# Layer-0 edge pass: one-instruction one-hot build from a PSUM iota, with the sum-buffer handshake folded into existing semaphores

A Trainium2 kernel in raw Bass, reviewed for correctness before it was run.

## The reference

~~~python
import numpy as np
import jax
import jax.numpy as jnp
def _softmax(x, axis=-1):
    return jax.nn.softmax(x, axis=axis)
def _gelu(x):
    return jax.nn.gelu(x, approximate=True)
def _silu(x):
    return jax.nn.silu(x)
def _sigmoid(x):
    return jax.nn.sigmoid(x)
def _layernorm(x, axis=-1, eps=1e-05):
    m = jnp.mean(x, axis=axis, keepdims=True)
    v = jnp.var(x, axis=axis, keepdims=True)
    return (x - m) / jnp.sqrt(v + eps)
def _scatter_add(tgt, idx, src, axis=0):
    return tgt.at[idx].add(src)
def _segment_sum(src, seg, n):
    return jax.ops.segment_sum(src, seg, n)
kernel_name = 'mk_gnn_preln_d2_gnn_r8_046941'
def setup_inputs(seed: int=0):
    np.random.seed(seed)
    _w = jnp.asarray
    def _rec_inputs():
        import jax
        import jax.numpy as jnp
        _gk = jax.random.key(seed)
        x = -0.0002117 + 1 * jax.random.normal(jax.random.fold_in(_gk, 1), (6250, 256), jnp.float32)
        src = jax.random.randint(jax.random.fold_in(_gk, 2), (100000,), 0, 6250, jnp.int32)
        dst = jax.random.randint(jax.random.fold_in(_gk, 3), (100000,), 0, 6250, jnp.int32)
        _o = jnp.argsort(dst, stable=True)
        src = src[_o]
        dst = dst[_o]
        edge_attr_64 = 0.000279952 + 1.00013 * jax.random.normal(jax.random.fold_in(_gk, 11), (100000, 64), jnp.float32)
        return (x, src, dst, edge_attr_64)
    x, src, dst, edge_attr_64 = _rec_inputs()
    def _L0_gnn_setup():
        import jax, jax.numpy as jnp
        import numpy as np
        N = 12500
        E = 40000
        CIN = 256
        EDIM = 64
        EEMB = 256
        H = 1024
        LN_EPS = 1e-05
        def _ln(x, g, b):
            m = jnp.mean(x, axis=-1, keepdims=True)
            v = jnp.var(x, axis=-1, keepdims=True)
            return (x - m) * jax.lax.rsqrt(v + LN_EPS) * g + b
        key = jax.random.key(seed)
        ks = jax.random.split(key, 16)
        def w(k, i, o):
            return (jax.random.normal(k, (i, o), jnp.float32) / np.sqrt(i)).astype(jnp.float32)
        return {'x': jax.random.normal(ks[0], (N, CIN), jnp.float32), 'edge_index': jax.random.randint(ks[1], (2, E), 0, N, dtype=jnp.int64), 'edge_attr': jax.random.normal(ks[2], (E, EDIM), jnp.float32), 'eps': jnp.float32(0.0), 'ee_w1': w(ks[3], EDIM, EEMB), 'ee_b1': jnp.zeros((EEMB,), jnp.float32), 'ee_w2': w(ks[4], EEMB, CIN), 'ee_b2': jnp.zeros((CIN,), jnp.float32), 'w1': w(ks[5], CIN, H), 'b1': jnp.zeros((H,), jnp.float32), 'g1': jnp.ones((H,), jnp.float32), 'be1': jnp.zeros((H,), jnp.float32), 'w2': w(ks[6], H, H), 'b2': jnp.zeros((H,), jnp.float32), 'g2': jnp.ones((H,), jnp.float32), 'be2': jnp.zeros((H,), jnp.float32), 'w3': w(ks[7], H, CIN), 'b3': jnp.zeros((CIN,), jnp.float32), 'bn_g': jnp.ones((CIN,), jnp.float32), 'bn_b': jnp.zeros((CIN,), jnp.float32)}
    _L0_gnn_all = _L0_gnn_setup()
    _L0_gnn_in = {k: v for k, v in _L0_gnn_all.items() if k in ('eps', 'ee_w1', 'ee_b1', 'ee_w2', 'ee_b2', 'w1', 'b1', 'g1', 'be1', 'w2', 'b2', 'g2', 'be2', 'w3', 'b3', 'bn_g', 'bn_b')}
    del _L0_gnn_all
    def _L1_gnn_setup():
        import jax, jax.numpy as jnp
        import numpy as np
        N = 6250
        E = 100000
        F_IN = 256
        K = 8
        F_OUT = 32
        NEG_SLOPE = 0.2
        key = jax.random.key(seed)
        k1, k2, k3, k4, k5, k6 = jax.random.split(key, 6)
        x = jax.random.normal(k1, (N, F_IN), dtype=jnp.float32)
        edge_index = jax.random.randint(k2, (2, E), 0, N, dtype=jnp.int64)
        W = jax.random.normal(k3, (F_IN, K * F_OUT), dtype=jnp.float32) * (2.0 / (F_IN + K * F_OUT)) ** 0.5
        b = jax.random.uniform(k4, (K * F_OUT,), dtype=jnp.float32)
        a_src = jax.random.normal(k5, (1, K, F_OUT), dtype=jnp.float32) * (2.0 / (K * F_OUT + 1)) ** 0.5
        a_trg = jax.random.normal(k6, (1, K, F_OUT), dtype=jnp.float32) * (2.0 / (K * F_OUT + 1)) ** 0.5
        return {'x': x, 'edge_index': edge_index, 'W': W, 'b': b, 'a_src': a_src, 'a_trg': a_trg}
    _L1_gnn_all = _L1_gnn_setup()
    _L1_gnn_in = {k: v for k, v in _L1_gnn_all.items() if k in ('W', 'b', 'a_src', 'a_trg')}
    del _L1_gnn_all
    return {'x': x, 'src': src, 'dst': dst, 'edge_attr_64': edge_attr_64, 'L0_gnn_eps': _L0_gnn_in['eps'], 'L0_gnn_ee_w1': _L0_gnn_in['ee_w1'], 'L0_gnn_ee_b1': _L0_gnn_in['ee_b1'], 'L0_gnn_ee_w2': _L0_gnn_in['ee_w2'], 'L0_gnn_ee_b2': _L0_gnn_in['ee_b2'], 'L0_gnn_w1': _L0_gnn_in['w1'], 'L0_gnn_b1': _L0_gnn_in['b1'], 'L0_gnn_g1': _L0_gnn_in['g1'], 'L0_gnn_be1': _L0_gnn_in['be1'], 'L0_gnn_w2': _L0_gnn_in['w2'], 'L0_gnn_b2': _L0_gnn_in['b2'], 'L0_gnn_g2': _L0_gnn_in['g2'], 'L0_gnn_be2': _L0_gnn_in['be2'], 'L0_gnn_w3': _L0_gnn_in['w3'], 'L0_gnn_b3': _L0_gnn_in['b3'], 'L0_gnn_bn_g': _L0_gnn_in['bn_g'], 'L0_gnn_bn_b': _L0_gnn_in['bn_b'], 'L1_gnn_W': _L1_gnn_in['W'], 'L1_gnn_b': _L1_gnn_in['b'], 'L1_gnn_a_src': _L1_gnn_in['a_src'], 'L1_gnn_a_trg': _L1_gnn_in['a_trg']}
def reference(x, src, dst, edge_attr_64, L0_gnn_eps, L0_gnn_ee_w1, L0_gnn_ee_b1, L0_gnn_ee_w2, L0_gnn_ee_b2, L0_gnn_w1, L0_gnn_b1, L0_gnn_g1, L0_gnn_be1, L0_gnn_w2, L0_gnn_b2, L0_gnn_g2, L0_gnn_be2, L0_gnn_w3, L0_gnn_b3, L0_gnn_bn_g, L0_gnn_bn_b, L1_gnn_W, L1_gnn_b, L1_gnn_a_src, L1_gnn_a_trg):
    import jax
    import jax.numpy as jnp
    def _L0_gnn_ref(x, edge_index, edge_attr, eps, ee_w1, ee_b1, ee_w2, ee_b2, w1, b1, g1, be1, w2, b2, g2, be2, w3, b3, bn_g, bn_b):
        import jax, jax.numpy as jnp
        import numpy as np
        N = 12500
        E = 40000
        CIN = 256
        EDIM = 64
        EEMB = 256
        H = 1024
        LN_EPS = 1e-05
        def _ln(x, g, b):
            m = jnp.mean(x, axis=-1, keepdims=True)
            v = jnp.var(x, axis=-1, keepdims=True)
            return (x - m) * jax.lax.rsqrt(v + LN_EPS) * g + b
        n = x.shape[0]
        sl = jnp.arange(n, dtype=edge_index.dtype)
        ei = jnp.concatenate([edge_index, jnp.stack([sl, sl], axis=0)], axis=1)
        ea = jnp.concatenate([edge_attr, jnp.zeros((n, edge_attr.shape[1]), edge_attr.dtype)], axis=0)
        src, dst = (ei[0], ei[1])
        e = jax.nn.relu(ea @ ee_w1 + ee_b1) @ ee_w2 + ee_b2
        msg = x[src] + e
        agg = jax.ops.segment_sum(msg, dst, num_segments=n)
        h = (1.0 + eps) * x + agg
        h = jax.nn.relu(_ln(h @ w1 + b1, g1, be1))
        h = jax.nn.relu(_ln(h @ w2 + b2, g2, be2))
        y = h @ w3 + b3
        out = x + y
        out = _ln(out, bn_g, bn_b)
        return jax.nn.relu(out)
    def _L1_gnn_ref(x, edge_index, W, b, a_src, a_trg):
        import jax, jax.numpy as jnp
        import numpy as np
        N = 6250
        E = 100000
        F_IN = 256
        K = 8
        F_OUT = 32
        NEG_SLOPE = 0.2
        n = x.shape[0]
        loops = jnp.arange(n, dtype=edge_index.dtype)
        src = jnp.concatenate([edge_index[0], loops])
        trg = jnp.concatenate([edge_index[1], loops])
        h_prime = (x @ W + b).reshape(n, K, F_OUT)
        h_src = jnp.sum(h_prime * a_src, axis=2)
        h_trg = jnp.sum(h_prime * a_trg, axis=2)
        e = h_src[src] + h_trg[trg]
        e = jax.nn.leaky_relu(e, negative_slope=NEG_SLOPE)
        e = e - jnp.max(e)
        exp_e = jnp.exp(e)
        denom = jax.ops.segment_sum(exp_e, trg, num_segments=n)
        alpha = exp_e / (denom[trg] + 1e-10)
        msg = h_prime[src] * alpha[:, :, None]
        out = jax.ops.segment_sum(msg, trg, num_segments=n)
        return out.reshape(n, K * F_OUT)
    edge_index = jnp.stack([src, dst])
    h = jnp.maximum(_layernorm(x, axis=-1), 0.0)
    x = x + _L0_gnn_ref(h, edge_index, edge_attr_64, L0_gnn_eps, L0_gnn_ee_w1, L0_gnn_ee_b1, L0_gnn_ee_w2, L0_gnn_ee_b2, L0_gnn_w1, L0_gnn_b1, L0_gnn_g1, L0_gnn_be1, L0_gnn_w2, L0_gnn_b2, L0_gnn_g2, L0_gnn_be2, L0_gnn_w3, L0_gnn_b3, L0_gnn_bn_g, L0_gnn_bn_b)
    h = jnp.maximum(_layernorm(x, axis=-1), 0.0)
    x = x + _L1_gnn_ref(h, edge_index, L1_gnn_W, L1_gnn_b, L1_gnn_a_src, L1_gnn_a_trg)
    return x
_drawn_inputs = setup_inputs
def setup_inputs(seed=0):
    import zlib
    import numpy as np
    out = dict(_drawn_inputs(seed))
    spreads = {'L0_gnn_ee_b1': (0.0, 0.322),
     'L0_gnn_ee_b2': (0.0, 0.1),
     'L0_gnn_b1': (0.0, 2.0),
     'L0_gnn_g1': (1.0, 0.2),
     'L0_gnn_be1': (0.0, 0.285),
     'L0_gnn_b2': (0.0, 0.1),
     'L0_gnn_g2': (1.0, 0.2),
     'L0_gnn_be2': (0.0, 0.27),
     'L0_gnn_b3': (0.0, 0.1),
     'L0_gnn_bn_g': (1.0, 0.2),
     'L0_gnn_bn_b': (0.0, 0.1)}
    factors = {'L1_gnn_a_trg': 23.262, 'L1_gnn_a_src': 3.138}
    for name, (base, spread) in spreads.items():
        noise = np.random.default_rng([zlib.crc32(name.encode()), seed]).standard_normal(out[name].shape)
        drawn = base * np.exp(spread * noise) if base else spread * noise
        out[name] = jnp.asarray(drawn.astype(out[name].dtype))
    for name, factor in factors.items():
        out[name] = (out[name] * factor).astype(out[name].dtype)
    return out
~~~

## The kernel before

This version passed the check below.

Parts that the change does not touch are left out, as marked.

~~~python
from contextlib import ExitStack
import concourse.bass as bass
from concourse import mybir
F32, F16, I32, I16 = mybir.dt.float32, mybir.dt.float16, mybir.dt.int32, mybir.dt.int16
BF16 = mybir.dt.bfloat16
ALU = mybir.AluOpType
ACT = mybir.ActivationFunctionType
AX = mybir.AxisListType.X
PE, DVE = mybir.EngineType.PE, mybir.EngineType.DVE
P = 128
N, D, E, ED, H = 6250, 256, 100000, 64, 1024
TN = 125
NT = N // TN
CB = 4
BE = CB * P
RING = 4
NB = -(-E // (BE * RING)) * RING
NBP = NB + RING
NCH = NBP * CB
KH, KD = H // P, D // P
HEADS, HD = 8, 32
TW = D + HEADS
AW = D + 2 * HEADS
LN_EPS = 1e-5
SLOPE = 0.2
GUARD = 1e-10
WS = 64.0
PG = 5
WROWS = KD + KH + KH * D // H
FAR = -1.0e30
CAP = 87.0
def build(nc, t, out):
    with ExitStack() as ctx:
        keep = Memory(nc, ctx)
        dram = {
            "tab0": nc.dram_tensor("tab0_scratch", (N, 2 * D), F16, kind="Internal").ap(),
            "tab1": nc.dram_tensor("tab1_scratch", (N, TW), F32, kind="Internal").ap(),
            "x1": nc.dram_tensor("x1_scratch", (N, D), F32, kind="Internal").ap(),
            "sched": nc.dram_tensor("sched_scratch", (2, NBP + 4), I32, kind="Internal").ap(),
            "spans": nc.dram_tensor("spans_scratch", (NBP + 4, 2), I32, kind="Internal").ap(),
        }
        sb = {"cols_in": keep.sem("cols_in")}
        for name, shape, dt in [
            ("acc", [P, NT, 2 * D], F32),
            ("ident", [P, P], F32), ("iota16", [P, TN], F16),
            ("negbase", [P, NT], F32), ("nodeid", [P, NT], F32),
            ("st", [P, NT, 2 * HEADS], F32),
            ("lneps", [P, 1], F32), ("rstd0", [P, NT], F32), ("nmr0", [P, NT], F32),
# ... lines 49 to 51 left out
        with ExitStack() as first:
# ... lines 53 to 57 left out
            with ExitStack() as edge_mlp:
                for name, shape, dt in [("ewa", [P, D], F16), ("ewb", [ED + 2, D], F16), ("dsts", [P, NCH + CB], F32)]:
                    sb[name] = Memory(nc, edge_mlp).sb(name, shape, dt)
                stale = prepare(nc, t, dram, sb)
# ... lines 62 to 65 left out
class Memory:
    def __init__(self, nc, ctx):
        self.nc, self.ctx, self.sems = nc, ctx, []
    def sb(self, name, shape, dt):
        return self.ctx.enter_context(self.nc.sbuf_tensor(name, shape, dt))
    def ps(self, name, shape, dt=F32):
        return self.ctx.enter_context(self.nc.psum_tensor(name, shape, dt))
    def sem(self, name):
        self.sems.append(self.ctx.enter_context(self.nc.semaphore(name)))
        return self.sems[-1]
def prepare(nc, t, dram, sb):
    with ExitStack() as ctx:
        m = Memory(nc, ctx)
        acc, rstd, nmr = sb["acc"], sb["rstd0"], sb["nmr0"]
        CH = NT // PG
        HALF = 112
# ... lines 82 to 99 left out
        cmp_ = m.sb("cmp_", [half, 4, NT - 1], F32)
        tile = m.sb("tile", [half, 4], F32)
        sched_sb = m.sb("sched_sb", [half, 2, 2], I32)
        spans_sb = m.sb("spans_sb", [half, 2, 2], I32)
# ... lines 104 to 121 left out
        def _(sp):
# ... lines 123 to 131 left out
            for p in range(2):
                line = dram["sched"][p]
                sp.dma_start(line[1:NBP + 1].rearrange("(p j) -> p j", j=2), sched_sb[:, p, :]).then_inc(stored, 16)
                sp.dma_start(line[0:1].unsqueeze(0), sched_sb[0:1, p, 0:1]).then_inc(stored, 16)
            for c in range(CH):
                sp.wait_ge(tb_ready, c + 1)
# ... lines 138 to 143 left out
        def _(pool):
# ... lines 145 to 148 left out
            pool.iota(ithr[:], [[TN, NT - 1]], base=TN, channel_multiplier=0).then_inc(iotas, 1)
            pool.dma_start(sb["dsts"][:], t["dst_cols"]).then_inc(cols_in, 16)
            pool.memset(acc[:, 0:NT // 2, D:2 * D], 0.0)
            pool.wait_ge(ld_small, 16 * 6)
            for c in range(CH):
                pool.wait_ge(norm_ready, c + 1)
                if c >= 2:
                    pool.wait_ge(t_free, c - 1)
                pool.tensor_tensor(ht[:, c % 2], acc[0:TN, tiles(c), 0:D], b2bc[:].unsqueeze(1).broadcast_to([TN, PG, D]),
                                   ALU.add).then_inc(t_ready, 1)
            pool.wait_ge(cols_in, 16)
        @block.scalar
        def _(act):
# ... lines 162 to 181 left out
            act.wait_ge(consts, 1)
            act.activation(acc[:, NT // 2:NT, D:2 * D], sb["lneps"][:].unsqueeze(2).broadcast_to([P, NT - NT // 2, D]), ACT.Copy, scale=0.0)
            for c in range(CH + 2):
                if c >= 2:
# ... lines 186 to 194 left out
        def _(dve):
# ... lines 196 to 201 left out
            dve.wait_ge(iotas, 5)
            settled(dve.tensor_copy(sb["iota16"][:], icol[:, 0:TN]))
            settled(dve.tensor_copy(sb["negbase"][:], ineg[:]))
            settled(dve.tensor_copy(sb["nodeid"][:], inode[:]))
            settled(dve.tensor_copy(thr[:], ithr[:]))
            settled(dve.tensor_scalar(sb["ident"][:], idiag[:], 0.0, None, ALU.is_equal))
            def stats(c):
                dve.wait_ge(ld_x[c], 32)
# ... lines 210 to 224 left out
            def low(c):
                dve.wait_ge(hi_ready, c + 1)
                settled(dve.tensor_tensor(tb[:, c % 2, :, D:2 * D], ht[:, c % 2], tb[:, c % 2, :, 0:D], ALU.subtract))
                dve.sem_inc(tb_ready, 1)
                dve.sem_inc(t_free, 1)
            dve.wait_ge(ld_dst, 16)
            for j in range(2):
                settled(dve.tensor_reduce(ext[:, j:j + 1], drow[:, j, :], AX, ALU.min))
                settled(dve.tensor_reduce(ext[:, 2 + j:3 + j], drow[:, j, :], AX, ALU.max))
            dve.wait_ge(ld_small, 16 * 6)
            settled(dve.tensor_scalar(eps1[:], eps1[:], 1.0, None, ALU.add))
            settled(dve.tensor_copy(sb["ewa"][:], er[:]))
            settled(dve.tensor_copy(ebh[:], ebr[:]))
            settled(dve.tensor_tensor(sb["ewb"][:], ebr[:], ebh[:], ALU.subtract))
            dve.sem_inc(eb_split, 1)
            stats(0)
            coefficients(0)
            settled(dve.tensor_tensor(cmp_[:], ext[:].unsqueeze(2).broadcast_to([half, 4, NT - 1]),
                                      thr[0:half, :].unsqueeze(1).broadcast_to([half, 4, NT - 1]), ALU.is_ge))
            settled(dve.tensor_reduce(tile[:], cmp_[:], AX, ALU.add))
            settled(dve.tensor_copy(sched_sb[:, 0, :], tile[:, 0:2]))
            settled(dve.tensor_scalar(sched_sb[:, 1, :], tile[:, 2:4], 1.0, None, ALU.add))
            dve.tensor_copy(spans_sb[:], sched_sb[:].rearrange("p c j -> p j c")).then_inc(sched_ready, 1)
            for c in range(CH + 2):
                if c >= 2:
                    low(c - 2)
                if 1 <= c < CH:
                    own(c - 1)
                if c + 1 < CH:
                    stats(c + 1)
                    coefficients(c + 1)
            own(CH - 1)
    return range(m.sems[0].num, m.sems[-1].num + 1)
def one_hot16(dve, out, iota16, dsts, negbase, b, tile, passed=None):
    for k in range(CB):
        ins = dve.tensor_scalar(out[:, k, :], iota16[:], dsts[:, bass.ds(CB * (b + 1) + k, 1)],
                                negbase[:, bass.ds(tile, 1)], ALU.subtract, ALU.is_equal)
        if passed is not None and k == 0:
            ins.then_inc(passed, 1)
    return ins
def tiles_of(nc, engine, table, b, n):
    why = "the schedule counts the tile bounds that a dst has passed: 0 to NT - 1, and one more for ends"
    both = []
    for part, least in ((0, 0), (1, 1)):
        _, v = nc.values_load_multi_w_load_instructions(
            table[0:1, part, bass.ds(b + 1, n)], engines=[engine], min_val=least, max_val=NT - 1 + part,
            skip_runtime_bounds_check_because=why)
        both.append(v)
    return list(zip(*both))
def edges0(nc, t, dram, sb):
    with ExitStack() as ctx:
        m = Memory(nc, ctx)
        acc, iota16, negbase, ewa, ewb = sb["acc"], sb["iota16"], sb["negbase"], sb["ewa"], sb["ewb"]
        srcs = sb["srcs"]
        dsts = sb["dsts"]
        DEEP = 6
        FULL, REST = divmod(NB, DEEP)
        table = sb["st"][0:1].rearrange("p t c -> p (t c)")[:, 0:2 * (NBP + 4)].bitcast(I32).rearrange("p (c n) -> p c n", c=2)
        rows = m.sb("rows", [P, DEEP, CB, 2 * D], F16)
        ea = m.sb("ea", [P, 2, BE], F32)
        eab = m.sb("eab", [P, 2, BE], F16)
        eah = m.sb("eah", [ED + 2, 2, BE], F16)
        rh = m.sb("rh", [P, 2, CB, D], F16)
        rl = m.sb("rl", [P, 2, CB, D], F16)
        hot = m.sb("hot", [P, 3, CB, TN], F16)
        w = sb["w"]
        centred = m.sb("centred", [P, H], F32)
        wsum = m.sb("wsum", [P, 1], F32)
        wneg = m.sb("wneg", [P, 1], F32)
        wmean = m.sb("wmean", [P, WROWS], F32)
        TURNS = (NB // RING - 1) // WROWS
        assert 1 + WROWS * TURNS == NB // RING
        mlp_ps = m.ps("mlp_ps", [P, 2, CB, D])
        sum_ps = m.ps("sum_ps", [TN, 3, 2 * D])
        used_ps = m.ps("used_ps", [1, 1])
        ld_tab = m.sem("ld_tab")
        rows_ready = [m.sem(f"rows_ready{s}") for s in range(DEEP)]
        ea_ready = [m.sem(f"ea_ready{s}") for s in range(2)]
        ea_free = m.sem("ea_free")
        ones_ready = m.sem("ones_ready")
        ea_high = m.sem("ea_high")
        ea_split = m.sem("ea_split")
        mlp_done = m.sem("mlp_done")
        r_high = m.sem("r_high")
        r_split = m.sem("r_split")
        r_free = m.sem("r_free")
        rows_free = m.sem("rows_free")
        x_chain = m.sem("x_chain")
        hot_ready = m.sem("hot_ready")
        sum_done = m.sem("sum_done")
        sum_free = m.sem("sum_free")
        xhot_ready = m.sem("xhot_ready")
        xsum_done = m.sem("xsum_done")
        chain_sem = m.sem("e_chain")
        w_loaded, w_taken = m.sem("w_loaded"), m.sem("w_taken")
        wneg_ready, w_centred, w_high, w_split = m.sem("wneg_ready"), m.sem("w_centred"), m.sem("w_high"), m.sem("w_split")
        w_chain = m.sem("w_chain")
        def whole(r):
            return w[:, bass.ds(r, 1)].rearrange("p a q n -> p (a q n)").bitcast(F32)
        def half(r, q):
            return w[:, bass.ds(r, 1), q, :].rearrange("p a n -> p (a n)")
        lines = m.sem("e_lines")
        block = ctx.enter_context(nc.Block())
        @block.sync
        def _(sp):
            sp.dma_start(table[:, :, 0:NBP + 1], dram["sched"][:, 0:NBP + 1].unsqueeze(0)).then_inc(ld_tab, 16)
            def load(b, s):
                eb = t["edge_t"][bass.ds(b, 1)].rearrange("a d e -> (a d) e")
                sp.dma_start(ea[0:ED, s, :], eb).then_inc(ea_ready[s], 16)
                sp.dma_start(ea[ED:P, s, :], eb).then_inc(ea_ready[s], 16)
            def turn(i):
                for u in range(RING):
                    sp.wait_ge(ea_free, 1)
                    sp.sem_inc(ea_free, -1)
                    load(RING * i + u + 1, (u + 1) % 2)
            def load_row(r):
                sp.dma_start(whole(r), t["w_rows"][bass.ds(r, 1)].rearrange("a p n -> (a p) n")).then_inc(w_loaded, 16)
            load(0, 0)
            sp.sem_inc(ea_free, 1)
            load_row(0)
            turn(0)
            with sp.Fori(0, WROWS - 1) as r:
                with sp.Fori(0, TURNS // 2) as k:
                    turn(TURNS * r + k + 1)
# ... lines 349 to 356 left out
        def _(pool):
            pool.memset(eah[ED:ED + 2, :, :], 1.0).then_inc(ones_ready, 1)
            for b in range(NB):
                if b >= DEEP:
                    pool.wait_ge(rows_free, b - DEEP + 1)
                for k in range(CB):
                    c = CB * b + k
                    pool.indirect_dma_start(
                        rows[:, b % DEEP, k, :], None, dram["tab0"],
                        bass.IndirectOffsetOnAxis(ap=srcs[:, c:c + 1], axis=0),
                    ).then_inc(rows_ready[b % DEEP], 16)
        @block.scalar
        def _(act):
# ... lines 370 to 383 left out
            def turn():
                for u in range(RING):
# ... lines 386 to 388 left out
                    act.sem_inc(mlp_done, -1)
                    act.wait_ge(r_free, 1)
                    act.sem_inc(r_free, -1)
                    act.activation(rh[:, s].rearrange("p k d -> p (k d)"), mlp_ps[:, s].rearrange("p k d -> p (k d)"),
                                   ACT.Relu).then_inc(r_high, 1)
            act.sem_inc(r_free, 2)
            act.sem_inc(w_split, 1)
            high_parts(0)
            turn()
            with act.Fori(0, WROWS) as r:
                with act.Fori(0, TURNS):
                    turn()
                row(r)
        @block.tensor
        def _(pe):
            def edge_mlp(s):
                pe.wait_ge(ea_split, 1)
                pe.sem_inc(ea_split, -1)
                pe.sem_inc(ea_free, 1)
                for k in range(CB):
                    e = slice(k * P, (k + 1) * P)
                    pe.matmul(mlp_ps[:, s, k, :], eab[:, s, e], ewa[:], start=True, stop=False)
                    ins = pe.matmul(mlp_ps[:, s, k, :], eah[:, s, e], ewb[:], start=False, stop=True)
                ins.then_inc(mlp_done, 1)
            def sums(out, h, ring, s):
                for k in range(CB):
                    lhs = hot[:, h, k, :]
                    pe.matmul(out[:, 0:D], lhs, rows[:, ring, k, 0:D], start=(k == 0), stop=False, skip_group_check=True)
                    pe.matmul(out[:, 0:D], lhs, rows[:, ring, k, D:2 * D], start=False, stop=False, skip_group_check=True)
                    pe.matmul(out[:, D:2 * D], lhs, rh[:, s, k, :], start=False, stop=False, skip_group_check=True)
                    ins = pe.matmul(out[:, D:2 * D], lhs, rl[:, s, k, :], start=False, stop=(k == CB - 1), skip_group_check=True)
                return ins
            pe.wait_ge(ld_tab, 16)
            pe.wait_ge(ones_ready, 1)
            pe.sem_inc(ones_ready, -1)
            pe.sem_inc(sum_free, 2)
            edge_mlp(0)
            def body(tiles, i, u):
                s = u % 2
                edge_mlp(1 - s)
                lo, end = tiles[u]
                pe.wait_ge(hot_ready, 1)
                pe.sem_inc(hot_ready, -1)
                pe.wait_ge(sum_free, 1)
                pe.sem_inc(sum_free, -1)
                pe.wait_ge(r_split, 1)
                pe.sem_inc(r_split, -1)
                pe.wait_ge(rows_ready[u], 16 * CB * (i + 1))
                sums(sum_ps[:, s, :], s, u, s).then_inc(sum_done, 1)
                with pe.If(end > lo + 1):
                    with pe.Fori(lo + 1, end):
                        pe.wait_ge(xhot_ready, 1)
                        pe.sem_inc(xhot_ready, -1)
                        sums(sum_ps[:, 2, :], 2, u, s).then_inc(xsum_done, 1)
                pe.matmul(used_ps[:], ewa[:, 0:1], ewa[:, 0:1], start=True, stop=True).then_inc(r_free, 1)
                pe.matmul(used_ps[:], ewa[:, 0:1], ewa[:, 0:1], start=True, stop=True).then_inc(rows_free, 1)
            with pe.Fori(0, FULL) as i:
                tiles = tiles_of(nc, PE, table, DEEP * i, DEEP)
                for u in range(DEEP):
                    body(tiles, i, u)
            tiles = tiles_of(nc, PE, table, DEEP * FULL, REST)
            for u in range(REST):
                body(tiles, FULL, u)
        @block.vector
        def _(dve):
            def low_parts(s):
                dve.wait_ge(ea_high, 2)
                dve.sem_inc(ea_high, -2)
                dve.tensor_tensor(eab[ED:P, s, :], ea[ED:P, s, :], eab[ED:P, s, :], ALU.subtract).then_inc(ea_split, 1)
            def add(s, lo):
                dve.wait_ge(chain_sem, 1)
                dve.sem_inc(chain_sem, -1)
                dve.wait_ge(sum_done, 1)
                dve.sem_inc(sum_done, -1)
                a = acc[0:TN, bass.ds(lo, 1), :].rearrange("p a c -> p (a c)")
                dve.tensor_tensor(a, a, sum_ps[:, s, :], ALU.add).then_inc(sum_free, 1)
            def extra_hot(b, x):
                one_hot16(dve, hot[:, 2], iota16, dsts, negbase, b, x).then_inc(xhot_ready, 1)
            def add_extra(x):
                dve.wait_ge(xsum_done, 1)
                dve.sem_inc(xsum_done, -1)
                ax = acc[0:TN, bass.ds(x, 1), :].rearrange("p a c -> p (a c)")
                dve.tensor_tensor(ax, ax, sum_ps[:, 2, :], ALU.add).then_inc(x_chain, 1)
                dve.wait_ge(x_chain, 1)
                dve.sem_inc(x_chain, -1)
            def main_hot(b, s, lo):
                one_hot16(dve, hot[:, s], iota16, dsts, negbase, b, lo, chain_sem).then_inc(hot_ready, 1)
            def low_activations(s):
                dve.wait_ge(r_high, 1)
                dve.sem_inc(r_high, -1)
                dve.scalar_tensor_tensor(out=rl[:, s].rearrange("p k d -> p (k d)"), in0=mlp_ps[:, s].rearrange("p k d -> p (k d)"),
                                         scalar=0.0, in1=rh[:, s].rearrange("p k d -> p (k d)"),
                                         op0=ALU.max, op1=ALU.subtract).then_inc(r_split, 1)
            def advance(b, s, lo, end, following):
                with dve.If(end > lo + 1):
                    extra_hot(b - 1, end - 1)
                    add(1 - s, lo)
                    low_parts(1 - s)
                    low_activations(s)
                    main_hot(b + 1, 1 - s, following)
                    add_extra(end - 1)
                    with dve.If(end > lo + 2):
                        with dve.Fori(lo + 1, end - 1) as x:
                            extra_hot(b - 1, x)
                            add_extra(x)
                with dve.Else():
                    low_parts(1 - s)
                    low_activations(s)
                    add(1 - s, lo)
                    main_hot(b + 1, 1 - s, following)
            dve.memset(wmean[:, 0:KD + KH], -WS / H)
            dve.memset(wmean[:, KD + KH:WROWS], 0.0).then_inc(w_chain, 1)
            dve.wait_ge(w_chain, 1)
            dve.sem_inc(w_chain, -1)
            dve.wait_ge(ld_tab, 16)
            main_hot(0, 0, tiles_of(nc, DVE, table, 0, 1)[0][0])
            dve.wait_ge(chain_sem, 1)
            dve.sem_inc(chain_sem, -1)
            low_parts(0)
            def turn(i):
                tiles = tiles_of(nc, DVE, table, RING * i - 1, RING + 2)
                for u in range(RING):
                    b, s = RING * i + u, u % 2
                    if u or not isinstance(i, int):
                        advance(b, s, *tiles[u], tiles[u + 2][0])
                    else:
                        low_parts(1 - s)
                        low_activations(s)
                        main_hot(b + 1, 1 - s, tiles[u + 2][0])
            def row_mean(r):
                dve.wait_ge(w_loaded, 16)
                dve.sem_inc(w_loaded, -16)
                dve.tensor_reduce(wsum[:], whole(r), AX, ALU.add).then_inc(w_chain, 1)
                dve.wait_ge(w_chain, 1)
                dve.sem_inc(w_chain, -1)
                dve.sem_inc(w_taken, 1)
                dve.tensor_tensor(wneg[:], wsum[:], wmean[:, bass.ds(r, 1)], ALU.mult).then_inc(wneg_ready, 1)
            def row_low(r):
                dve.wait_ge(w_high, 1)
                dve.sem_inc(w_high, -1)
                dve.tensor_tensor(half(r, 1), centred[:], half(r, 0), ALU.subtract).then_inc(w_split, 1)
            turn(0)
            for _ in range(4):
                dve.sem_inc(lines, 1)
            with dve.Fori(0, WROWS) as r:
                row_mean(r)
                with dve.Fori(0, TURNS) as k:
                    turn(TURNS * r + k + 1)
                row_low(r)
            lo, end = tiles_of(nc, DVE, table, NB - 1, 1)[0]
            add((NB - 1) % 2, lo)
# ... lines 540 to 544 left out
def nodes(nc, t, dram, sb, stale):
    with ExitStack() as ctx:
# ... lines 547 to 585 left out
        rrow = m.sb("rrow", [TN, 2], F32)
        z_ps = [m.ps(f"z{j}_ps", [P, 2, 512]) for j in (1, 2)]
        tv_ps = m.ps("tv_ps", [P, 3, TN])
        hv_ps = m.ps("hv_ps", [P, 3, TN])
        y_ps = m.ps("y_ps", [P, D])
        gp_ps = m.ps("gp_ps", [P, 512])
        t_ps, h_ps, v_ps = tv_ps[:, 0:KD, :], hv_ps[:, 0:KD, :], [hv_ps[:, KD, :], tv_ps[:, KD, :]]
        g_ps = gp_ps[:, 0:KD * TN].rearrange("p (k n) -> p k n", n=TN)
# ... lines 594 to 629 left out
        def one(ap, i):
            return ap[bass.ds(i, 1)].rearrange("a p c -> (a p) c")
        def bodies(eng, body):
            first, last = 4, NT - 2
# ... lines 634 to 640 left out
        def has(i, back, ahead=0):
            return not isinstance(i, int) or 0 <= i + ahead - back < NT
        block = ctx.enter_context(nc.Block())
        @block.sync
# ... lines 645 to 666 left out
        def _(pool):
            def turnable(i, p):
                pool.tensor_copy(ur[:, p, :], acc[0:TN, bass.ds(i, 1), :].rearrange("p a c -> p (a c)")).then_inc(ur_ready, 1)
            turnable(0, 0)
            turnable(1, 1)
# ... lines 672 to 683 left out
            def body(i, p):
# ... lines 685 to 689 left out
                if has(i, 0):
                    pool.tensor_copy(acc[0:TN, bass.ds(i, 1), 0:TW].rearrange("p a c -> p (a c)"), zero[0:TN, :].broadcast_to([TN, TW]))
                if has(i, 0):
                    folded(0)
# ... lines 694 to 709 left out
        def _(pe):
            def turn(i, p):
# ... lines 712 to 715 left out
                ins.then_inc(t_done, 1)
            def products(out, hi, lo, whi, wlo, n, ks=None, rows=False):
                for k in ks or range(n):
                    for q, (x_, w_) in enumerate(((hi, whi), (lo, whi), (hi, wlo))):
                        lhs, rhs = (x_(k), w_(k)) if rows else (w_(k), x_(k))
                        ins = pe.matmul(out, lhs, rhs, start=(k == 0 and q == 0), stop=(k == n - 1 and q == 2))
                return ins
            def hidden(j, half, outputs, n, hi, lo, whi, wlo):
# ... lines 724 to 736 left out
            def output(ks):
                return products(y_ps[0:TN, 0:D], lambda k: ah[1][:, 0, k, :], lambda k: al[1][:, 0, k, :],
                                lambda k: w3(k, 0), lambda k: w3(k, 1), KH, ks, rows=True)
            def variance(j):
                pe.wait_ge(ssq_ready[j], 1)
                pe.sem_inc(ssq_ready[j], -1)
                pe.matmul(v_ps[j], ones[:], ssq[j], start=True, stop=True).then_inc(var_done[j], 1)
            pe.sem_inc(y_free, 1)
            pe.sem_inc(p_free, 1)
            FIRST = 3
# ... lines 747 to 757 left out
            def bias_sums():
                pe.wait_ge(ld_cols, 16)
                pe.wait_ge(ones_ready, 1)
                pe.matmul(y_ps[:, 0:KH], ones[:], cols["b1"][:], start=True, stop=True)
                pe.matmul(y_ps[:, KH:2 * KH], ones[:], cols["b2"][:], start=True, stop=True).then_inc(csum_done, 1)
            def scores():
                pe.wait_ge(ld_att, 32)
# ... lines 765 to 835 left out
        def _(act):
# ... lines 837 to 861 left out
            def squares():
# ... lines 863 to 866 left out
                act.activation(a[0][:], z[0][:], ACT.Square).then_inc(sq_ready[0], 1)
            def activated(j, g, be, between=None):
                act.wait_ge(zn_ready[j], 1)
                act.sem_inc(zn_ready[j], -1)
# ... lines 871 to 886 left out
            def body(i, p):
# ... lines 888 to 912 left out
                if has(i, 2):
                    act.wait_ge(hx_ready[p], 16)
                    act.sem_inc(hx_ready[p], -16)
                    act.activation(hx[:, p, 0, :], hx[:, p, 1, :], ACT.Relu, bias=sb["nmr0"][0:TN, bass.ds(i - 2, 1)],
                                   scale=sb["rstd0"][0:TN, bass.ds(i - 2, 1)]).then_inc(h0_ready, 1)
                if has(i, 1):
                    biased(1, "b2", 1)
# ... lines 920 to 924 left out
        def _(dve):
# ... lines 926 to 962 left out
            def squares():
                dve.wait_ge(z2_ready, 1)
                dve.sem_inc(z2_ready, -1)
                dve.tensor_tensor(a[1][:], z[1][:], z[1][:], ALU.mult).then_inc(sq_ready[1], 1)
            def scaled(j, read=None):
                dve.wait_ge(sd_ready[j], 1)
                dve.sem_inc(sd_ready[j], -1)
# ... lines 970 to 973 left out
                dve.sem_inc(chain_sem, -1)
                dve.tensor_tensor(z[j][:], z[j][:], rstd[j][:].unsqueeze(1).broadcast_to([P, KH, TN]), ALU.mult).then_inc(zn_ready[j], 1)
            def low(j, slot):
                dve.wait_ge(ah_ready[j], 1)
                dve.sem_inc(ah_ready[j], -1)
                dve.tensor_tensor(al[j][:, slot], a[j][:], ah[j][:, slot], ALU.subtract).then_inc(chain_sem, 1)
                dve.wait_ge(chain_sem, 1)
                dve.sem_inc(chain_sem, -1)
# ... lines 982 to 999 left out
            def low_h():
                dve.wait_ge(hh_ready, 1)
                dve.sem_inc(hh_ready, -1)
                dve.scalar_tensor_tensor(out=hl[:], in0=h_ps, scalar=1.0 / WS, in1=hh[:],
                                         op0=ALU.mult, op1=ALU.subtract).then_inc(h_split, 1)
            low_h()
            score_parts()
            def body(i, p):
# ... lines 1008 to 1062 left out
                if has(i, 4):
                    dve.tensor_copy(sb["st"][0:TN, bass.ds(i - 4, 1), :].rearrange("p a c -> p (a c)"), prow[:, D:AW]).then_inc(st_kept, 1)
                if isinstance(i, int) and i == 0:
                    scores_kept()
            bodies(dve, body)
def split3(dve, chain_sem, x, parts, rest):
    dve.tensor_copy(parts[0], x).then_inc(chain_sem, 1)
    dve.wait_ge(chain_sem, 1)
    dve.sem_inc(chain_sem, -1)
    dve.tensor_tensor(rest, x, parts[0], ALU.subtract).then_inc(chain_sem, 1)
    dve.wait_ge(chain_sem, 1)
    dve.sem_inc(chain_sem, -1)
    dve.tensor_copy(parts[1], rest).then_inc(chain_sem, 1)
    dve.wait_ge(chain_sem, 1)
    dve.sem_inc(chain_sem, -1)
    dve.tensor_tensor(parts[2], rest, parts[1], ALU.subtract).then_inc(chain_sem, 1)
    dve.wait_ge(chain_sem, 1)
    dve.sem_inc(chain_sem, -1)
# ... lines 1081 to 1089 left out
def edges1(nc, t, dram, sb, keep):
# ... lines 1091 to 1094 left out
    with ExitStack() as ctx:
# ... lines 1096 to 1098 left out
        KT = TN + 1
        TC = 2 * HEADS
        PAIR = RING // 2
        DEEP = 2 * RING
# ... lines 1103 to 1153 left out
        LAST = NB // RING - 1
# ... lines 1155 to 1174 left out
        def _(sp):
            dst_rows = t["dst_flat"].rearrange("(b r e) -> b (r e)", r=PAIR, e=BE)
            def load(pair, h):
                sp.dma_start(dstb[:, h * PAIR:(h + 1) * PAIR, :].rearrange("p r e -> p (r e)"),
                             dst_rows[bass.ds(pair, 1)].broadcast_to([P, PAIR * BE])).then_inc(dstb_ready[h], 16)
            load(0, 0)
            sp.dma_start(table[:, 0:NBP + 1, :], dram["spans"][0:NBP + 1, :].unsqueeze(0)).then_inc(ld_tab, 16)
            load(1, 1)
            x1_v, fits = dram["x1"].rearrange("(t p) c -> p t c", p=TN), 2 * D - TW
            tab_v = dram["tab1"].rearrange("(t p) c -> p t c", p=TN)
            def load_x1(tiles):
                sp.dma_start(acc[0:TN, tiles, TW:2 * D], x1_v[:, tiles, 0:fits]).then_inc(ld_x1, 16)
                sp.dma_start(x1_tail[:, tiles, :], x1_v[:, tiles, fits:D]).then_inc(ld_x1, 16)
            def load_self(tile):
                sp.dma_start(hs[:], tab_v[:, bass.ds(tile, 1), 0:D].rearrange("p a c -> p (a c)")).then_inc(hs_ready, 16)
            load_self(NT - 1)
            load_x1(slice(LAST + 1, NT))
# ... lines 1192 to 1205 left out
        def _(pool):
            for b in range(NB):
                if b == 1:
                    pool.dma_start(dsts[:], t["dst_cols"]).then_inc(ld_dst, 16)
                if b >= DEEP:
                    pool.wait_ge(rows_free, b - DEEP + 1)
                for k in range(CB):
                    c = CB * b + k
# ... lines 1214 to 1218 left out
        def _(act):
            act.activation(tiny[:], sb["lneps"][0:1, :], ACT.Exp)
            def exponents(s, row):
                act.activation(feat[:, row, :, D:TW], d[:, s], ACT.Exp)
                act.activation(p_ps[:], d[:, s], ACT.Exp).then_inc(p_ready, 1)
            def scaled(tile, heads):
                for h in heads:
                    f = slice(h * HD, (h + 1) * HD)
# ... lines 1227 to 1253 left out
        def _(pe):
            def targets(out, h, tile, first):
                for k in range(CB):
                    lhs = hot_t[0:KT, h, k * P:(k + 1) * P]
# ... lines 1258 to 1271 left out
            def other_sums(row, lo, end):
                with pe.If(end > lo + 1):
                    with pe.Fori(lo + 1, end):
                        pe.wait_ge(xhot_ready, 1)
                        pe.sem_inc(xhot_ready, -1)
                        sums(sum_ps[2], RING, row).then_inc(xsum_done, 1)
            def prepared(s, row, lo, end):
                targets(ht_ps[s], row, lo, True)
                other_targets(ht_ps[s], lo, end)
                pe.matmul(used_ps[:], ident[:, 0:1], ident[:, 0:1], start=True, stop=True).then_inc(ht_done, 1)
            pe.wait_ge(smax_in, 1)
            pe.sem_inc(smax_in, -1)
            pe.transpose(sum_ps[0][0:HEADS, 0:TN], part[:], ident[0:TN, 0:TN]).then_inc(smax_turned, 1)
            pe.wait_ge(diag_ready, 1)
            pe.sem_inc(diag_ready, -1)
            pe.matmul(sum_ps[1][:, 0:HEADS], ones[:, 0:TN], diag[:], start=True, stop=True).then_inc(smax_done, 1)
            pe.wait_ge(ld_tab, 16)
            pe.wait_ge(trg_ready, 1)
# ... lines 1290 to 1298 left out
            def body_of(spans):
                def body(i, u):
# ... lines 1301 to 1303 left out
                    await_(pe, feat_ready, i, u)
                    sums(sum_ps[s], u, u).then_inc(sum_done, 1)
                    if has(i, u, 3):
                        await_(pe, hot_t_ready, i, u)
# ... lines 1308 to 1322 left out
        def _(dve):
# ... lines 1324 to 1327 left out
            def slot_of(slot):
                return rows[:, bass.ds(slot, 1)].rearrange("p a k c -> p (a k) c")
            def node_hot(slot, row, tile):
                return dve.tensor_scalar(hot_t[0:KT, slot, :], dstb[0:KT, row, :], nid[0:KT, bass.ds(tile, 1)], None, ALU.is_equal)
            def first_hot(row, lo):
# ... lines 1333 to 1346 left out
            def weighted(u, slot):
                p = p_ps[:].unsqueeze(3).broadcast_to([P, CB, HEADS, HD])
                return dve.tensor_tensor(feat[:, u, :, 0:D].rearrange("p k (h f) -> p k h f", h=HEADS),
                                         slot_of(slot)[:, :, 0:D].rearrange("p k (h f) -> p k h f", h=HEADS), p, ALU.mult)
            def add(slot, tile):
                a = acc[0:TN, bass.ds(tile, 1), 0:TW].rearrange("p a c -> p (a c)")
                return dve.tensor_tensor(a, a, sum_ps[slot][:], ALU.add)
            def add_self(tile):
                dve.wait_ge(hs_scaled, 1)
                dve.sem_inc(hs_scaled, -1)
                a = acc[0:TN, bass.ds(tile, 1), 0:D].rearrange("p a c -> p (a c)")
                dve.tensor_tensor(a, a, hs[:], ALU.add).then_inc(hs_free, 1)
            def edge_hot(slot, b, tile):
                at = dsts[:, bass.ds(CB * (b + 1), CB)].unsqueeze(2).broadcast_to([P, CB, TN])
                return dve.scalar_tensor_tensor(out=hot[:, slot], in0=at, scalar=negbase[:, bass.ds(tile, 1)],
                                                in1=iota_ps[:].unsqueeze(1).broadcast_to([P, CB, TN]),
                                                op0=ALU.add, op1=ALU.is_equal)
            def extra_hot(b, x):
                edge_hot(RING, b, x).then_inc(xhot_ready, 1)
            def add_extra(x):
                dve.wait_ge(xsum_done, 1)
# ... lines 1368 to 1417 left out
            def body_of(spans, half):
                def body(i, u):
# ... lines 1420 to 1422 left out
                    def usual():
# ... lines 1424 to 1441 left out
                        if has(i, u, 1):
                            await_(dve, e_ready, i, u, 1, 2)
                            shifted(following, 1 - s).then_inc(d_ready, 1)
                            edge_hot(following, b + 1, spans[u + 2][0]).then_inc(rows_free, 1)
                        if u == RING - 2:
                            dve.tensor_tensor(maxima[:], maxima[:], e[:], ALU.max).then_inc(max_read, 1)
# ... lines 1448 to 1500 left out
def finish(nc, t, dram, sb, maxima, selfmax, ctrg, x1_tail, out):
    with ExitStack() as ctx:
# ... lines 1503 to 1510 left out
        FB = 5
# ... lines 1512 to 1515 left out
        ON_ACT = (3, 6, 9)
# ... lines 1517 to 1521 left out
        HALF = 112
# ... lines 1523 to 1545 left out
        def _(pe):
# ... lines 1547 to 1550 left out
            pe.sem_inc(mrow_ready, -1)
            pe.matmul(top_ps[:], ones[:], mrow[:], start=True, stop=True).then_inc(top_done, 1)
        @block.vector
        def _(dve):
# ... lines 1555 to 1587 left out
_PLAIN = ["x", "L0_gnn_eps", "L0_gnn_ee_w1", "L0_gnn_ee_b1", "L0_gnn_ee_w2", "L0_gnn_ee_b2", "L1_gnn_W"]
_COLS = ["L0_gnn_b1", "L0_gnn_g1", "L0_gnn_be1", "L0_gnn_b2", "L0_gnn_g2", "L0_gnn_be2",
         "L1_gnn_a_src", "L1_gnn_a_trg", "L1_gnn_b", "L0_gnn_ee_b1"]
_ROWS = ["L0_gnn_b3", "L0_gnn_bn_g", "L0_gnn_bn_b", "L1_gnn_b"]
def kernel(**inputs):
# ... lines 1593 to 1612 left out
    t = {n: nc.dram_tensor(n, v.shape, mybir.dt.from_np(v.dtype), kind="ExternalInput").ap() for n, v in a.items()}
    out = nc.dram_tensor("out", (N, D), F32, kind="ExternalOutput").ap()
# ... lines 1615 to 1618 left out
~~~

## The change

The change replaces the four `tensor_scalar` instructions of `one_hot16` with a single `scalar_tensor_tensor` over all CB chunks. It compares `dst + negbase` with an fp32 iota kept in PSUM, so that the Vector instruction has only one SBUF tensor input. All eight PSUM banks are already in use, so the iota shares a tensor with the 1x1 dummy output `used_ps`. The `sum_free` semaphore goes away because `hot_ready` already follows the add that frees the sum buffer, and `chain_sem` is now raised by the add itself.

~~~diff
--- before.py
+++ after.py
@@ -254,15 +254,13 @@
                     stats(c + 1)
                     coefficients(c + 1)
             own(CH - 1)
     return range(m.sems[0].num, m.sems[-1].num + 1)
-def one_hot16(dve, out, iota16, dsts, negbase, b, tile, passed=None):
-    for k in range(CB):
-        ins = dve.tensor_scalar(out[:, k, :], iota16[:], dsts[:, bass.ds(CB * (b + 1) + k, 1)],
-                                negbase[:, bass.ds(tile, 1)], ALU.subtract, ALU.is_equal)
-        if passed is not None and k == 0:
-            ins.then_inc(passed, 1)
-    return ins
+def one_hot16(dve, out, iota_ps, dsts, negbase, b, tile):
+    at = dsts[:, bass.ds(CB * (b + 1), CB)].unsqueeze(2).broadcast_to([P, CB, TN])
+    return dve.scalar_tensor_tensor(out=out, in0=at, scalar=negbase[:, bass.ds(tile, 1)],
+                                    in1=iota_ps.unsqueeze(1).broadcast_to([P, CB, TN]),
+                                    op0=ALU.add, op1=ALU.is_equal)
 def tiles_of(nc, engine, table, b, n):
     why = "the schedule counts the tile bounds that a dst has passed: 0 to NT - 1, and one more for ends"
     both = []
     for part, least in ((0, 0), (1, 1)):
@@ -295,9 +293,10 @@
         TURNS = (NB // RING - 1) // WROWS
         assert 1 + WROWS * TURNS == NB // RING
         mlp_ps = m.ps("mlp_ps", [P, 2, CB, D])
         sum_ps = m.ps("sum_ps", [TN, 3, 2 * D])
-        used_ps = m.ps("used_ps", [1, 1])
+        used_iota_ps = m.ps("used_iota_ps", [P, TN + 1])
+        iota_ps, used_ps = used_iota_ps[:, 0:TN], used_iota_ps[0:1, TN:TN + 1]
         ld_tab = m.sem("ld_tab")
         rows_ready = [m.sem(f"rows_ready{s}") for s in range(DEEP)]
         ea_ready = [m.sem(f"ea_ready{s}") for s in range(2)]
         ea_free = m.sem("ea_free")
@@ -311,9 +310,8 @@
         rows_free = m.sem("rows_free")
         x_chain = m.sem("x_chain")
         hot_ready = m.sem("hot_ready")
         sum_done = m.sem("sum_done")
-        sum_free = m.sem("sum_free")
         xhot_ready = m.sem("xhot_ready")
         xsum_done = m.sem("xsum_done")
         chain_sem = m.sem("e_chain")
         w_loaded, w_taken = m.sem("w_loaded"), m.sem("w_taken")
@@ -420,18 +418,15 @@
                 return ins
             pe.wait_ge(ld_tab, 16)
             pe.wait_ge(ones_ready, 1)
             pe.sem_inc(ones_ready, -1)
-            pe.sem_inc(sum_free, 2)
             edge_mlp(0)
             def body(tiles, i, u):
                 s = u % 2
                 edge_mlp(1 - s)
                 lo, end = tiles[u]
                 pe.wait_ge(hot_ready, 1)
                 pe.sem_inc(hot_ready, -1)
-                pe.wait_ge(sum_free, 1)
-                pe.sem_inc(sum_free, -1)
                 pe.wait_ge(r_split, 1)
                 pe.sem_inc(r_split, -1)
                 pe.wait_ge(rows_ready[u], 16 * CB * (i + 1))
                 sums(sum_ps[:, s, :], s, u, s).then_inc(sum_done, 1)
@@ -439,10 +434,10 @@
                     with pe.Fori(lo + 1, end):
                         pe.wait_ge(xhot_ready, 1)
                         pe.sem_inc(xhot_ready, -1)
                         sums(sum_ps[:, 2, :], 2, u, s).then_inc(xsum_done, 1)
-                pe.matmul(used_ps[:], ewa[:, 0:1], ewa[:, 0:1], start=True, stop=True).then_inc(r_free, 1)
-                pe.matmul(used_ps[:], ewa[:, 0:1], ewa[:, 0:1], start=True, stop=True).then_inc(rows_free, 1)
+                pe.matmul(used_ps, ewa[:, 0:1], ewa[:, 0:1], start=True, stop=True).then_inc(r_free, 1)
+                pe.matmul(used_ps, ewa[:, 0:1], ewa[:, 0:1], start=True, stop=True).then_inc(rows_free, 1)
             with pe.Fori(0, FULL) as i:
                 tiles = tiles_of(nc, PE, table, DEEP * i, DEEP)
                 for u in range(DEEP):
                     body(tiles, i, u)
@@ -460,20 +455,20 @@
                 dve.sem_inc(chain_sem, -1)
                 dve.wait_ge(sum_done, 1)
                 dve.sem_inc(sum_done, -1)
                 a = acc[0:TN, bass.ds(lo, 1), :].rearrange("p a c -> p (a c)")
-                dve.tensor_tensor(a, a, sum_ps[:, s, :], ALU.add).then_inc(sum_free, 1)
+                dve.tensor_tensor(a, a, sum_ps[:, s, :], ALU.add).then_inc(chain_sem, 1)
             def extra_hot(b, x):
-                one_hot16(dve, hot[:, 2], iota16, dsts, negbase, b, x).then_inc(xhot_ready, 1)
+                one_hot16(dve, hot[:, 2], iota_ps, dsts, negbase, b, x).then_inc(xhot_ready, 1)
             def add_extra(x):
                 dve.wait_ge(xsum_done, 1)
                 dve.sem_inc(xsum_done, -1)
                 ax = acc[0:TN, bass.ds(x, 1), :].rearrange("p a c -> p (a c)")
                 dve.tensor_tensor(ax, ax, sum_ps[:, 2, :], ALU.add).then_inc(x_chain, 1)
                 dve.wait_ge(x_chain, 1)
                 dve.sem_inc(x_chain, -1)
             def main_hot(b, s, lo):
-                one_hot16(dve, hot[:, s], iota16, dsts, negbase, b, lo, chain_sem).then_inc(hot_ready, 1)
+                one_hot16(dve, hot[:, s], iota_ps, dsts, negbase, b, lo).then_inc(hot_ready, 1)
             def low_activations(s):
                 dve.wait_ge(r_high, 1)
                 dve.sem_inc(r_high, -1)
                 dve.scalar_tensor_tensor(out=rl[:, s].rearrange("p k d -> p (k d)"), in0=mlp_ps[:, s].rearrange("p k d -> p (k d)"),
@@ -496,15 +491,15 @@
                     low_activations(s)
                     add(1 - s, lo)
                     main_hot(b + 1, 1 - s, following)
             dve.memset(wmean[:, 0:KD + KH], -WS / H)
+            dve.tensor_copy(iota_ps, iota16[:])
             dve.memset(wmean[:, KD + KH:WROWS], 0.0).then_inc(w_chain, 1)
             dve.wait_ge(w_chain, 1)
             dve.sem_inc(w_chain, -1)
             dve.wait_ge(ld_tab, 16)
             main_hot(0, 0, tiles_of(nc, DVE, table, 0, 1)[0][0])
-            dve.wait_ge(chain_sem, 1)
-            dve.sem_inc(chain_sem, -1)
+            dve.sem_inc(chain_sem, 1)
             low_parts(0)
             def turn(i):
                 tiles = tiles_of(nc, DVE, table, RING * i - 1, RING + 2)
                 for u in range(RING):
~~~

## The check

The check is the build for the chip, then a run in the instruction-level simulator with its race detector on. The run must end, and the outputs must be finite and agree with the reference within bounds. The ways it can end:

A. it passes
B. a data race: two accesses to the same memory (SBUF, PSUM or DRAM) that nothing orders, a PSUM bank conflict among them
C. a semaphore race: a wait that different increments can meet, or an increment or clear that is not ordered with a wait and can change what the wait sees
D. deadlock or hang: instructions wait on each other for ever, whether the build finds the cycle, the simulator stops, or the run times out
E. NaN or inf turns up in an output or on the way
F. wrong values: finite, but they differ from the reference by more than the check allows
G. a read of memory that was never written or still holds another tile's data, or an access out of bounds
H. the build refuses the kernel: no space, an operand or instruction that the hardware rules do not allow, or a check of the builder such as low-precision accumulation
I. the chip stops the program with an error

## The review, before the run

**PSUM bank shared by PE and DVE (least trusted).** `mlp_ps` takes 2·4·256·4 = 8192 B, which is four banks, and `sum_ps` takes three. `used_iota_ps` `[P, TN + 1]` is 504 B in the eighth bank. DVE reads columns 0–124 on all partitions. PE writes column 125 of partition 0, in the same bank and quadrant 0. The bytes are disjoint but the bank is not. The Trainium skill's page "PSUM — Partial Sum Buffer" says that two engines on one bank × quadrant collide even at disjoint columns, and that the guard must be by bank.

What orders the two, trip by trip:
- PE body(b) runs its sums (`sum_done`), then any extras, then the two `pe.matmul(used_ps, ...)` that raise `r_free` and `rows_free`.
- DVE builds `main_hot(b+1)` after `low_activations(b)` raises `r_split`. That same `r_split` releases PE's sums(b) and the dummies behind them. DVE does not wait for dummies(b) before this one-hot. PE does not wait for `hot_ready` of b+1 until body(b+1), which is after dummies(b).
- `main_hot(b+2)` follows `add` of block b, which waits for `sum_done`. That increment sits on the last sums matmul, before the dummies, so this pair is unordered too.

In time they often miss each other. The sums are 16 matmuls of 256 columns, about 1.7 µs warm, against about 1.3 µs for an add plus a one-hot. The extras path is tighter: the dummies follow the extra sums while DVE goes through `add`, `low_parts`, `low_activations` and `main_hot`. No semaphore keeps them apart. A detector that compares bytes stays silent; one that treats a bank as the unit reports this.

**Iota survives the dummies' `start=True`.** It clears bits, not data. `edge_mlp` already depends on this: k=0 and k=1 share a bank, and k=1's start precedes the ACT read of k=0. Safe.

**Iota initialisation.** `tensor_copy(iota_ps, iota16[:])` precedes the memset that raises `w_chain`, which is awaited before `main_hot(0)`. The first `wmean` memset already relied on a later DVE completion covering an earlier one. The first dummy follows `hot_ready` of block 0. Safe.

**`sum_free` removed.** PE writes `sum_ps[s]` for b after `hot_ready` of b. `main_hot(b)` is issued in `advance(b-1)` after the add of b-2, which read `sum_ps[s]`, in both branches. Blocks 0 and 1 have no earlier reader. Safe.

**`hot` reuse.** `main_hot(b+2)` overwrites `hot[s]` after the add that waited for `sum_done` of b. `hot_ready` reaches at most 2, and its increments come in order from one engine. Unchanged and safe.

**`chain_sem`.** There is one initial `sem_inc`. Each add then waits for 1, takes 1 and gives 1 on completion. The first add, in `advance(1)`, finds 1. Successive adds into one `acc` tile are ordered. It ends at 1; `rows_free` and `rows_ready` already ended nonzero, so a nonzero end was tolerated. No deadlock.

**Extras.** `sum_ps[2]` and `hot[2]` keep their `xhot_ready`, `xsum_done` and `x_chain` order.

**Arithmetic and shapes.** The old test was `iota - dst == negbase`; the new one is `dst + negbase == iota`. Both are exact for integers up to 6249. `dsts[:, bass.ds(CB * (b + 1), CB)]` covers the same columns; b = NB stays inside NCH + CB. Output `[P, CB, TN]` matches `hot[:, s]`.

**Operand rules.** There is one PSUM tensor input, an fp32 PSUM write, and a fp16 SBUF output as in `low_activations`. `edge_hot` in the second edge pass already uses the same instruction form. Space is unchanged at eight banks.

Everything but the shared bank closes on a line of code. The forecast rests on the check counting unordered same-bank access as a race.

Chances: A 38%, B 53%, C 2%, D 2%, E 0.5%, F 1.5%, G 1%, H 1.5%, I 0.5%.

Forecast: B

## The result

The version failed with a data race.

~~~text
PsumBankConflict: PSUM bank conflict (core 0): PE WRITE(used_iota_ps) and the earlier DVE READ(used_iota_ps) both use PSUM bank 7, partitions 0-31, and nothing orders them: the earlier instruction is DVE instruction #167 and engine PE is only synchronized with DVE instructions through #166. Two engines may not access one 2048-byte PSUM bank within the same 32-partition quadrant at the same time, reads included and whether or not their bytes overlap (here partitions 0-127 on DVE and 0-0 on PE): the bank is one single-ported RAM per partition and the hardware does not arbitrate. On trn2 the NEFF runs to completion and NRT reports TRAINIUM_NC_ERROR_TYPE_PSUM_COLLISION (NRT_EXEC_COMPLETED_WITH_ERR, code 1004), a colliding read can return corrupted data and a colliding Activation or DVE write is mostly dropped; measured for every pairing of a PE write, an Activation read or write and a DVE read or write in one block, clean across quadrants and across banks. Order the two with a semaphore wait, or put them on different banks. (neuron-cc's scheduler fences such pairs, in a pass concourse does not run; Tile serializes the accesses to each PSUM bank.)
Prior Instruction I-4289 : DVE TensorScalarPtr out=[dt.float16@hot_set+500:[[1500, 128], [1, 500]]] in=[dt.float32@dsts_set+8:[[804, 128], [1, 4], [0, 125]], dt.float32@negbase_set:R[DVE_tmp_4292][[50, 128], [1, 1]], dt.float32@used_iota_ps_set:[[126, 128], [0, 4], [1, 125]]] op0=AluOpType.add reverse0=False op1=AluOpType.is_equal reverse1=False apply_transpose=False is_tensor_scalar_addr=False is_scalar_tensor_tensor=True is_tensor_tensor_scan=False negate_second_output=False  update:S[hot_ready]++1
Current Instruction I-3626 :  PE Matmult out=[dt.float32@used_iota_ps_set+125:[[126, 1], [1, 1]]] in=[dt.float16@ewa_set:[[256, 128], [1, 1]], dt.float16@ewa_set:[[256, 128], [1, 1]]] start_tensor_calc=True stop_tensor_calc=True tile_size=(128, 32) tile_position=(0, 0)  update:S[r_free]++1
~~~

## The repair

A later version passed the same check. Against the failing version:

~~~diff
--- before.py
+++ after.py
@@ -288,20 +288,19 @@
         w = sb["w"]
         centred = m.sb("centred", [P, H], F32)
         wsum = m.sb("wsum", [P, 1], F32)
         wneg = m.sb("wneg", [P, 1], F32)
         wmean = m.sb("wmean", [P, WROWS], F32)
         TURNS = (NB // RING - 1) // WROWS
         assert 1 + WROWS * TURNS == NB // RING
         mlp_ps = m.ps("mlp_ps", [P, 2, CB, D])
         sum_ps = m.ps("sum_ps", [TN, 3, 2 * D])
-        used_iota_ps = m.ps("used_iota_ps", [P, TN + 1])
-        iota_ps, used_ps = used_iota_ps[:, 0:TN], used_iota_ps[0:1, TN:TN + 1]
+        iota_ps = m.ps("e_iota_ps", [P, TN])[:]
         ld_tab = m.sem("ld_tab")
         rows_ready = [m.sem(f"rows_ready{s}") for s in range(DEEP)]
         ea_ready = [m.sem(f"ea_ready{s}") for s in range(2)]
         ea_free = m.sem("ea_free")
         ones_ready = m.sem("ones_ready")
         ea_high = m.sem("ea_high")
         ea_split = m.sem("ea_split")
         mlp_done = m.sem("mlp_done")
         r_high = m.sem("r_high")
@@ -429,20 +428,18 @@
                 pe.wait_ge(r_split, 1)
                 pe.sem_inc(r_split, -1)
                 pe.wait_ge(rows_ready[u], 16 * CB * (i + 1))
                 sums(sum_ps[:, s, :], s, u, s).then_inc(sum_done, 1)
                 with pe.If(end > lo + 1):
                     with pe.Fori(lo + 1, end):
                         pe.wait_ge(xhot_ready, 1)
                         pe.sem_inc(xhot_ready, -1)
                         sums(sum_ps[:, 2, :], 2, u, s).then_inc(xsum_done, 1)
-                pe.matmul(used_ps, ewa[:, 0:1], ewa[:, 0:1], start=True, stop=True).then_inc(r_free, 1)
-                pe.matmul(used_ps, ewa[:, 0:1], ewa[:, 0:1], start=True, stop=True).then_inc(rows_free, 1)
             with pe.Fori(0, FULL) as i:
                 tiles = tiles_of(nc, PE, table, DEEP * i, DEEP)
                 for u in range(DEEP):
                     body(tiles, i, u)
             tiles = tiles_of(nc, PE, table, DEEP * FULL, REST)
             for u in range(REST):
                 body(tiles, FULL, u)
         @block.vector
         def _(dve):
@@ -451,18 +448,21 @@
                 dve.sem_inc(ea_high, -2)
                 dve.tensor_tensor(eab[ED:P, s, :], ea[ED:P, s, :], eab[ED:P, s, :], ALU.subtract).then_inc(ea_split, 1)
             def add(s, lo):
                 dve.wait_ge(chain_sem, 1)
                 dve.sem_inc(chain_sem, -1)
                 dve.wait_ge(sum_done, 1)
                 dve.sem_inc(sum_done, -1)
                 a = acc[0:TN, bass.ds(lo, 1), :].rearrange("p a c -> p (a c)")
                 dve.tensor_tensor(a, a, sum_ps[:, s, :], ALU.add).then_inc(chain_sem, 1)
+            def used():
+                dve.sem_inc(r_free, 1)
+                dve.sem_inc(rows_free, 1)
             def extra_hot(b, x):
                 one_hot16(dve, hot[:, 2], iota_ps, dsts, negbase, b, x).then_inc(xhot_ready, 1)
             def add_extra(x):
                 dve.wait_ge(xsum_done, 1)
                 dve.sem_inc(xsum_done, -1)
                 ax = acc[0:TN, bass.ds(x, 1), :].rearrange("p a c -> p (a c)")
                 dve.tensor_tensor(ax, ax, sum_ps[:, 2, :], ALU.add).then_inc(x_chain, 1)
                 dve.wait_ge(x_chain, 1)
                 dve.sem_inc(x_chain, -1)
@@ -480,22 +480,24 @@
                     add(1 - s, lo)
                     low_parts(1 - s)
                     low_activations(s)
                     main_hot(b + 1, 1 - s, following)
                     add_extra(end - 1)
                     with dve.If(end > lo + 2):
                         with dve.Fori(lo + 1, end - 1) as x:
                             extra_hot(b - 1, x)
                             add_extra(x)
+                    used()
                 with dve.Else():
                     low_parts(1 - s)
                     low_activations(s)
                     add(1 - s, lo)
+                    used()
                     main_hot(b + 1, 1 - s, following)
             dve.memset(wmean[:, 0:KD + KH], -WS / H)
             dve.tensor_copy(iota_ps, iota16[:])
             dve.memset(wmean[:, KD + KH:WROWS], 0.0).then_inc(w_chain, 1)
             dve.wait_ge(w_chain, 1)
             dve.sem_inc(w_chain, -1)
             dve.wait_ge(ld_tab, 16)
             main_hot(0, 0, tiles_of(nc, DVE, table, 0, 1)[0][0])
             dve.sem_inc(chain_sem, 1)
~~~

## Which parts matter

Each of these was run through the same check:

- only the part of the repair at lines 438 to 439 (from `pe.matmul(used_ps, ewa[:, 0:1], ewa[:, 0:1], start=True, stop=True).th`) of the failing version: deadlocked ("DeadlockException: Deadlock detected! / simulate(): machine quiescent with 5 timeline(s) still parked — deadlock: /   core 0 I-3418: parked on SemWait { wait: SyncWait { sync_type: semaphore, id: 146, ant_name: Some("r_free"), wait_mode: sem_ge_imm, wait_value: Some(1), wait_reg: None }, receive_overhead_ns: 4 }")
- only the part of the repair at lines 460 to 460 (from `def extra_hot(b, x):`) of the failing version: failed with a data race, as before
- the repair without its part at lines 297 to 298 (from `used_iota_ps = m.ps("used_iota_ps", [P, TN + 1])`) of the failing version: passed the check
- the repair without its part at lines 489 to 489 (from `with dve.Else():`) of the failing version: deadlocked ("DeadlockException: Deadlock detected! / simulate(): machine quiescent with 5 timeline(s) still parked — deadlock: /   core 0 I-3455: parked on SemWait { wait: SyncWait { sync_type: semaphore, id: 146, ant_name: Some("r_free"), wait_mode: sem_ge_imm, wait_value: Some(1), wait_reg: None }, receive_overhead_ns: 4 }")
- the repair without its part at lines 493 to 493 (from `main_hot(b + 1, 1 - s, following)`) of the failing version: deadlocked ("DeadlockException: Deadlock detected! / simulate(): machine quiescent with 5 timeline(s) still parked — deadlock: /   core 0 I-3418: parked on SemWait { wait: SyncWait { sync_type: semaphore, id: 146, ant_name: Some("r_free"), wait_mode: sem_ge_imm, wait_value: Some(1), wait_reg: None }, receive_overhead_ns: 4 }")

## Why

**The lines.** `used_iota_ps = m.ps("used_iota_ps", [P, TN + 1])` puts two things in one PSUM bank: `iota_ps`, which DVE reads in every `one_hot16`, and `used_ps`, which PE writes. The writers are the two dummies at the end of the PE `body`, `pe.matmul(used_ps, ...)` with `.then_inc(r_free, 1)` and `.then_inc(rows_free, 1)`. In the version before, the dummies' bank held only `used_ps`, and DVE did not read it.

**The two instructions.** The DVE read has `dsts_set+8` as input and `hot_set+500` as output, and it raises `hot_ready`. Offset 8 is `CB * (b + 1)` with b = 1. Offset 500 is one slot of CB·TN = 4·125. This is `main_hot(1, 1, ...)`, issued at u = 0 of `turn(0)`. The PE write raises `r_free`, so it is the first dummy of a body. Its column offset is 125 and it lies on partition 0.

**The order that is missing.**
- At u = 0 of `turn(0)`, DVE issues `low_parts(1 - s)`, `low_activations(s)`, `main_hot(b + 1, ...)`. `low_activations` raises `r_split`.
- PE `body` of block 0 waits for `ea_split`, `hot_ready` of block 0, `r_split` and the rows. It then runs its sums and goes on to the dummies.
- PE takes `hot_ready` of block 1 only in the next body. A dummy not ordered after `main_hot(1)` therefore belongs to block 0.

This agrees with "engine PE is only synchronized with DVE instructions through #166". Number 166 fits `low_activations` of block 0, which directly precedes number 167 in DVE code. Nothing holds the dummy behind number 167, and nothing holds number 167 behind the dummy. Bank 7 and partitions 0-31 are common to both, although columns 0–124 and column 125 do not overlap.

**What removes it.** The repair deletes the dummies, so PE no longer writes bank 7. Their two increments move to DVE as `used()`, after the adds. This is a cure. `add` has already passed `dve.wait_ge(sum_done, 1)`, and in the branch with extra tiles `used()` follows every `add_extra`, each of which waits for `xsum_done`. PE's reads of `rows`, `rh` and `rl` are over when the credit is given. A bare `sem_inc` suffices because it announces PE work that DVE has already awaited.

**What the runs of parts show.**
- Deleting the dummies alone deadlocked on `r_free`. In code order, ACT first gives itself two credits (`act.sem_inc(r_free, 2)`), then takes one per block at `act.wait_ge(r_free, 1)`. The giver was the end of the PE body, and it is gone. ACT, out of credits at its third block, waits for increments that no engine makes.
- Leaving out either call of `used()` deadlocked on `r_free` as well, so both branches must give the credit.
- Adding only the definition of `used` left the race as before.
- The repair without lines 297 to 298 passed. Giving the iota its own tensor has no part in the cure, since an unwritten `used_ps` does no harm.

The removal of `sum_free`, the new use of `chain_sem`, and the `one_hot16` arithmetic all remain in the version that passed.

**Not settled.** Only the first pair was reported. That later one-hots are unordered against the dummies follows from reading the code. No run shows how often the two overlap in time.

## On a chip

It could do harm on a chip. The Trainium skill's "PSUM — Partial Sum Buffer" page reports that overlapping accesses by TensorE writes and VectorE reads to one bank and quadrant raised `PSUM_COLLISION` even at disjoint columns, with status 1004 and mostly wrong data for the reader, which here could corrupt a one-hot. Whether the one-column dummies would in fact meet a one-hot in time on silicon is not shown.

## The review in hindsight

The forecast was right, and so was the mechanism. The deciding step was to go by the bank and then ask for an ordering edge in each direction: "DVE does not wait for dummies(b) before this one-hot. PE does not wait for `hot_ready` of b+1 until body(b+1), which is after dummies(b)." The two are unordered from b = 0. The report names exactly that pair for block 0.

The weak point is the confidence. The review gave A 38% on the thought that "A detector that compares bytes stays silent", and it spent a paragraph on "In time they often miss each other". Outcome B as listed already counts a PSUM bank conflict among the races, and the skill page the review had cited sets the guard by bank and not by address. Durations do not order anything, and the report rests on missing synchronization, not on a measured overlap.

Other closures held: the use of `chain_sem`, the removal of `sum_free`, and the operand rules all remain in the version that passed. The survival of the iota under `start=True` agrees with the skill page, but the passing version does not test it, because the dummies are gone.

## What to carry to other kernels

When a value is moved into PSUM for one engine to read, list every other engine that touches the same 2 KiB bank in the same 32-partition quadrant, including dummy matmuls that exist only to raise a semaphore. Disjoint columns do not separate them, so each pair needs a semaphore edge, a different bank or a different quadrant. When such a dummy is removed, the increments that a wait still counts on must be given elsewhere on every branch, after the work they announce; here each run that left both increments out, on one branch or altogether, ended in a deadlock on `r_free`.
